# DLRM tower kernel: ten x0 slots with the product formed in place, shared id storage, and the dense tower cut into single matmuls across the steps

A Trainium2 kernel in raw Bass, reviewed for correctness before it was run.

## The reference

~~~python
import numpy as np
import jax
import jax.numpy as jnp
def _softmax(x, axis=-1):
    return jax.nn.softmax(x, axis=axis)
def _gelu(x):
    return jax.nn.gelu(x, approximate=True)
def _silu(x):
    return jax.nn.silu(x)
def _sigmoid(x):
    return jax.nn.sigmoid(x)
def _layernorm(x, axis=-1, eps=1e-05):
    m = jnp.mean(x, axis=axis, keepdims=True)
    v = jnp.var(x, axis=axis, keepdims=True)
    return (x - m) / jnp.sqrt(v + eps)
def _scatter_add(tgt, idx, src, axis=0):
    return tgt.at[idx].add(src)
def _segment_sum(src, seg, n):
    return jax.ops.segment_sum(src, seg, n)
kernel_name = 'mk_dlrm_tower_d1_rec_r8_2d8ee4'
def setup_inputs(seed: int=0):
    np.random.seed(seed)
    _w = jnp.asarray
    def _rec_inputs():
        import jax
        import jax.numpy as jnp
        _tk = jax.random.key(seed)
        dense_ctx = jax.random.normal(jax.random.fold_in(_tk, 190), (2048, 16), jnp.float32)
        ids = jnp.stack([jax.random.randint(jax.random.fold_in(_tk, 200 + f), (2048,), 0, v, jnp.int32) for f, v in enumerate([12500, 1250, 1250, 125000, 1000, 1250, 12500, 1000, 12500, 125000, 1000, 12500, 1250, 1000, 125000, 1000])], axis=1)
        tbl_0 = 0.05 * jax.random.normal(jax.random.fold_in(_tk, 500 + 0), (12500, 16), jnp.float32)
        tbl_1 = 0.05 * jax.random.normal(jax.random.fold_in(_tk, 500 + 1), (1250, 16), jnp.float32)
        tbl_2 = 0.05 * jax.random.normal(jax.random.fold_in(_tk, 500 + 2), (1250, 16), jnp.float32)
        tbl_3 = 0.05 * jax.random.normal(jax.random.fold_in(_tk, 500 + 3), (125000, 16), jnp.float32)
        tbl_4 = 0.05 * jax.random.normal(jax.random.fold_in(_tk, 500 + 4), (1000, 16), jnp.float32)
        tbl_5 = 0.05 * jax.random.normal(jax.random.fold_in(_tk, 500 + 5), (1250, 16), jnp.float32)
        tbl_6 = 0.05 * jax.random.normal(jax.random.fold_in(_tk, 500 + 6), (12500, 16), jnp.float32)
        tbl_7 = 0.05 * jax.random.normal(jax.random.fold_in(_tk, 500 + 7), (1000, 16), jnp.float32)
        tbl_8 = 0.05 * jax.random.normal(jax.random.fold_in(_tk, 500 + 8), (12500, 16), jnp.float32)
        tbl_9 = 0.05 * jax.random.normal(jax.random.fold_in(_tk, 500 + 9), (125000, 16), jnp.float32)
        tbl_10 = 0.05 * jax.random.normal(jax.random.fold_in(_tk, 500 + 10), (1000, 16), jnp.float32)
        tbl_11 = 0.05 * jax.random.normal(jax.random.fold_in(_tk, 500 + 11), (12500, 16), jnp.float32)
        tbl_12 = 0.05 * jax.random.normal(jax.random.fold_in(_tk, 500 + 12), (1250, 16), jnp.float32)
        tbl_13 = 0.05 * jax.random.normal(jax.random.fold_in(_tk, 500 + 13), (1000, 16), jnp.float32)
        tbl_14 = 0.05 * jax.random.normal(jax.random.fold_in(_tk, 500 + 14), (125000, 16), jnp.float32)
        tbl_15 = 0.05 * jax.random.normal(jax.random.fold_in(_tk, 500 + 15), (1000, 16), jnp.float32)
        _rk = jax.random.fold_in(_tk, 7)
        r_x0 = -0.000233584 + 0.999828 * jax.random.normal(jax.random.fold_in(_rk, 101), (2048, 39, 16), jnp.float32)
        W_top1 = 0.0606339 * jax.random.normal(jax.random.fold_in(_tk, 801), (272, 512), jnp.float32)
        W_top2 = 0.0441942 * jax.random.normal(jax.random.fold_in(_tk, 802), (512, 256), jnp.float32)
        W_top3 = 0.0625 * jax.random.normal(jax.random.fold_in(_tk, 803), (256, 1), jnp.float32)
        b_top1 = jnp.zeros((512,), jnp.float32)
        b_top2 = jnp.zeros((256,), jnp.float32)
        return (dense_ctx, ids, tbl_0, tbl_1, tbl_2, tbl_3, tbl_4, tbl_5, tbl_6, tbl_7, tbl_8, tbl_9, tbl_10, tbl_11, tbl_12, tbl_13, tbl_14, tbl_15, r_x0, W_top1, b_top1, W_top2, b_top2, W_top3)
    dense_ctx, ids, tbl_0, tbl_1, tbl_2, tbl_3, tbl_4, tbl_5, tbl_6, tbl_7, tbl_8, tbl_9, tbl_10, tbl_11, tbl_12, tbl_13, tbl_14, tbl_15, r_x0, W_top1, b_top1, W_top2, b_top2, W_top3 = _rec_inputs()
    def _L0_rec_setup():
        import jax, jax.numpy as jnp
        import numpy as np
        B, S, F, D, K = (1024, 16, 39, 16, 16)
        key = jax.random.key(seed)
        k1, k2, k3, k4, k5 = jax.random.split(key, 5)
        xl = jax.random.normal(k1, (B, S, D), dtype=jnp.float32)
        x0 = jax.random.normal(k2, (B, F, D), dtype=jnp.float32)
        w = jnp.broadcast_to(jnp.eye(D, dtype=jnp.float32), (K, D, D)) + 0.02 * jax.random.normal(k3, (K, D, D), dtype=jnp.float32)
        alpha = jnp.ones((S * F, K), dtype=jnp.float32) + 0.02 * jax.random.normal(k4, (S * F, K), dtype=jnp.float32)
        hv = jnp.ones((K, D, 1), dtype=jnp.float32) + 0.02 * jax.random.normal(k5, (K, D, 1), dtype=jnp.float32)
        return {'xl': xl, 'x0': x0, 'w': w, 'alpha': alpha, 'hv': hv}
    _L0_rec_all = _L0_rec_setup()
    _L0_rec_in = {k: v for k, v in _L0_rec_all.items() if k in ('w', 'alpha', 'hv')}
    del _L0_rec_all
    return {'dense_ctx': dense_ctx, 'ids': ids, 'tbl_0': tbl_0, 'tbl_1': tbl_1, 'tbl_2': tbl_2, 'tbl_3': tbl_3, 'tbl_4': tbl_4, 'tbl_5': tbl_5, 'tbl_6': tbl_6, 'tbl_7': tbl_7, 'tbl_8': tbl_8, 'tbl_9': tbl_9, 'tbl_10': tbl_10, 'tbl_11': tbl_11, 'tbl_12': tbl_12, 'tbl_13': tbl_13, 'tbl_14': tbl_14, 'tbl_15': tbl_15, 'r_x0': r_x0, 'W_top1': W_top1, 'b_top1': b_top1, 'W_top2': W_top2, 'b_top2': b_top2, 'W_top3': W_top3, 'L0_rec_w': _L0_rec_in['w'], 'L0_rec_alpha': _L0_rec_in['alpha'], 'L0_rec_hv': _L0_rec_in['hv']}
def reference(dense_ctx, ids, tbl_0, tbl_1, tbl_2, tbl_3, tbl_4, tbl_5, tbl_6, tbl_7, tbl_8, tbl_9, tbl_10, tbl_11, tbl_12, tbl_13, tbl_14, tbl_15, r_x0, W_top1, b_top1, W_top2, b_top2, W_top3, L0_rec_w, L0_rec_alpha, L0_rec_hv):
    import jax
    import jax.numpy as jnp
    def _L0_rec_ref(xl, x0, w, alpha, hv):
        import jax, jax.numpy as jnp
        import numpy as np
        B, S, F, D, K = (1024, 16, 39, 16, 16)
        b, s, d = xl.shape
        f = x0.shape[1]
        A = jnp.repeat(x0, s, axis=1)
        Bm = jnp.repeat(xl, f, axis=2).reshape(b, s * f, d)
        out = jnp.einsum('bnh,bnd,nk,khd,kd->bkh', A, Bm, alpha, w, hv[..., 0])
        return out
    e = jnp.stack([tbl_0[ids[:, 0]], tbl_1[ids[:, 1]], tbl_2[ids[:, 2]], tbl_3[ids[:, 3]], tbl_4[ids[:, 4]], tbl_5[ids[:, 5]], tbl_6[ids[:, 6]], tbl_7[ids[:, 7]], tbl_8[ids[:, 8]], tbl_9[ids[:, 9]], tbl_10[ids[:, 10]], tbl_11[ids[:, 11]], tbl_12[ids[:, 12]], tbl_13[ids[:, 13]], tbl_14[ids[:, 14]], tbl_15[ids[:, 15]]], axis=1)
    z = _L0_rec_ref(e, r_x0, L0_rec_w, L0_rec_alpha, L0_rec_hv)
    z = z.reshape(z.shape[0], -1)
    h = jnp.concatenate([z, dense_ctx], axis=1)
    h = jnp.maximum(h @ W_top1 + b_top1, 0.0)
    h = jnp.maximum(h @ W_top2 + b_top2, 0.0)
    y = h @ W_top3
    return y
_drawn_inputs = setup_inputs
def setup_inputs(seed=0):
    import zlib
    import numpy as np
    out = dict(_drawn_inputs(seed))
    spreads = {'b_top1': (0.0, 0.1), 'b_top2': (0.0, 0.1)}
    factors = {}
    for name, (base, spread) in spreads.items():
        noise = np.random.default_rng([zlib.crc32(name.encode()), seed]).standard_normal(out[name].shape)
        drawn = base * np.exp(spread * noise) if base else spread * noise
        out[name] = jnp.asarray(drawn.astype(out[name].dtype))
    for name, factor in factors.items():
        out[name] = (out[name] * factor).astype(out[name].dtype)
    return out
~~~

## The kernel before

This version passed the check below.

~~~python
from contextlib import ExitStack
import concourse.bass as bass
from concourse import mybir
B, F, S, D, K = 2048, 39, 16, 16, 16
P = 128
BT = 4
CH = BT * P
NCH = B // CH
FT = (F + 7) // 8
HP = D // 2
QH = HP // 2
HB = CH // 2
UNITS = 2 * FT
CW = 8
ZW = 2 * K
X_SLOTS = 5
VOCAB = [12500, 1250, 1250, 125000, 1000, 1250, 12500, 1000, 12500, 125000, 1000, 12500, 1250, 1000, 125000, 1000]
TP = 125
NEW = [[0, 1, 2, 3], [4, 5, 6], [7, 8, 9], [10, 11, 12, 13], [14, 15]]
PAIRS = [(1, 2), (4, 5), (7, 10), (13, 15)]
NP = len(PAIRS)
HOT = [7, 10, 13, 15, 4, 5, 1, 2]
HEAD_TABLES = list(PAIRS[0])
TABLES = HEAD_TABLES + [f for f in HOT if f not in HEAD_TABLES]
KT = {f: VOCAB[f] // TP for f in HOT}
KT_AT = {f: sum(KT[g] for g in TABLES[:n]) for n, f in enumerate(TABLES)}
KT_ALL = sum(KT.values())
HEAD = sum(KT[f] for f in HEAD_TABLES)
SIZES = [(0, 5, 8), (5, 8, 10)]
assert all(KT[f] == size for lo, hi, size in SIZES for f in HOT[lo:hi])
H1, H2 = 512, 256
def _windows():
    found = []
    for ft in range(FT):
        fs = range(8 * ft, min(8 * ft + 8, F))
        found.append(next((base, inner) for base in range(S * D) for inner in range(4, 9)
                          if all(0 <= 256 * f // F - (base + 13 * (f % 8 // 2) + inner * (f % 2))
                                 and (256 * f + 255) // F - (base + 13 * (f % 8 // 2) + inner * (f % 2)) < CW
                                 for f in fs)))
    return found
WINDOWS = _windows()
def window_start(f):
    base, inner = WINDOWS[f // 8]
    return base + 13 * (f % 8 // 2) + inner * (f % 2)
AT_IDENT, AT_H_MASK, AT_K_MASK, AT_ROW = 0, P, 3 * P, 3 * P + K
N_CONSTS = AT_ROW + len(SIZES)
EC = max(window_start(f) for f in range(8 * FT)) + CW
PAIRS_0 = {-1: [(0, 0), (0, 1)], 0: [(0, 2)], 1: [(0, 3)], 2: [(1, 0)], 3: [(1, 1)], 5: [(1, 2)], 6: [(1, 3)]}
WINS_0 = {-1: [(0, 0), (0, 1)], 1: [(0, 2)], 2: [(0, 3)], 3: [(0, 4)], 5: [(1, 0)], 6: [(1, 1)], 7: [(1, 2)],
          8: [(1, 3)], 9: [(1, 4)]}
PAIRS_N = {0: [(1, 0)], 2: [(1, 1)], 4: [(1, 2)], 5: [(1, 3)]}
WINS_N = {5: [(1, 0)], 6: [(1, 1)], 7: [(1, 2)], 8: [(1, 3)], 9: [(1, 4)]}
TOWER_STEPS = [[("layer1", 0), ("layer1", 1)], [("layer1", 2), ("layer1", 3)], [("layer2", 0)], [("layer2", 1)],
               [("layer3", 0)]]
def program(nc, t):
    fp32, bf16, fp16, i32 = mybir.dt.float32, mybir.dt.bfloat16, mybir.dt.float16, mybir.dt.int32
    ALU, ACT = mybir.AluOpType, mybir.ActivationFunctionType
    AX = mybir.AxisListType
    ctx = ExitStack()
    with ctx:
        def sb(name, shape, dt):
            return ctx.enter_context(nc.sbuf_tensor(name, shape, dt))
        def sem(name):
            return ctx.enter_context(nc.semaphore(name))
        banks = [ctx.enter_context(nc.psum_tensor(f"bank{n}", [P, 512], fp32)) for n in range(8)]
        z_bank, o_bank, v_bank, w_bank = banks[0:2], banks[2:4], banks[4], banks[5:8]
        consts = sb("consts", [P, N_CONSTS], fp32)
        ident = consts[:, AT_IDENT:AT_IDENT + P]
        h_mask = consts[:, AT_H_MASK:AT_H_MASK + 2 * P]
        k_mask = consts[:, AT_K_MASK:AT_K_MASK + K]
        alpha = sb("alpha", [P, FT, K], fp32)
        alpha_r = sb("alpha_r", [P, 2, FT, K], fp32)
        alpha_p = sb("alpha_p", [P, FT, 3, K], bf16)
        w_hv = sb("w_hv", [P, 2, D + 1], fp32)
        v_dk = sb("v_dk", [P, 2, D], fp32)
        v_diag = sb("v_diag", [P, 2, 2 * P], fp32)
        m_w = sb("m_w", [P, FT, 2 * P], fp32)
        table = sb("table", [TP, KT_ALL, D], fp32)
        parts = sb("parts", [TP, KT_ALL, 3, D], bf16)
        ids_all = sb("ids_all", [P, B // P, S], i32)
        ids_now = sb("ids_now", [P, BT, S], i32)
        ids_flat = sb("ids_flat", [P, S * B // P], i32)
        ids_half = sb("ids_half", [P, S * B // P], fp16)
        ids_b = sb("ids_b", [TP, len(HOT), B - CH], fp16)
        ids_b0 = sb("ids_b0", [TP, len(HOT), CH], fp16)
        onehot = sb("onehot", [TP, 2, max(KT.values()), CH], bf16)
        e = sb("e", [P, BT, EC], fp32)
        e_cols = sb("e_cols", [P, BT, FT * P], fp32)
        e_win = sb("e_win", [P, FT, CH], fp32)
        x0 = sb("x0", [P, X_SLOTS, HP * HB], fp32)
        prod = sb("prod", [P, 2, HP * HB], fp32)
        tower = sb("tower", [P, FT * D // 4 * P + FT * P], fp32)
        h1 = tower[:, 0:4 * HB].rearrange("p (a c) -> p a c", a=H1 // P)
        h2 = tower[:, 4 * HB:6 * HB].rearrange("p (a c) -> p a c", a=H2 // P)
        z_t = tower[:, 6 * HB:8 * HB].rearrange("p (a c) -> p a c", a=2)
        n_win = FT * D // 2 * P
        windows_c = tower[:, 0:n_win // 2].bitcast(bf16).rearrange("p (g d c) -> p g d c", g=FT, d=D // 2)
        ab = tower[:, n_win // 2:n_win // 2 + FT * P].rearrange("p (g c) -> p g c", g=FT)
        rest_1 = sb("rest_1", [TP, 2, HEAD, D], fp32)
        spare = x0[:, 3:5, :].rearrange("p a c -> p (a c)")
        n_rest = (KT_ALL - HEAD) * D
        rest = [spare[0:TP, n * n_rest:(n + 1) * n_rest].rearrange("p (k d) -> p k d", d=D) for n in range(2)]
        ab_t = spare[:, 2 * n_rest:2 * n_rest + FT * 2 * P].rearrange("p (g a c) -> p g a c", g=FT, a=2)
        w1_ctx = sb("w1_ctx", [D, H1 + B], fp32)
        w1_z = sb("w1_z", [P, 2, H1], fp32)
        w2 = sb("w2", [P, H1 // P, H2], fp32)
        b_w3 = sb("b_w3", [P, (H1 + 2 * H2) // P], fp32)
        b1, b2, w3 = b_w3[:, 0:H1 // P], b_w3[:, H1 // P:(H1 + H2) // P], b_w3[:, (H1 + H2) // P:]
        y_row = sb("y_row", [1, HB], fp32)
        in_ids = sem("in_ids")
        in_ids_flat = sem("in_ids_flat")
        ids_stored = sem("ids_stored")
        in_ids_b0 = [sem(f"in_ids_b0_{n}") for n in range(2)]
        in_ids_b = [sem(f"in_ids_b_{n}") for n in range(2)]
        ids_rel = sem("ids_rel")
        in_small = sem("in_small")
        in_alpha = sem("in_alpha")
        in_win = sem("in_win")
        in_table_1 = sem("in_table_1")
        in_tables = sem("in_tables")
        in_tower = sem("in_tower")
        in_x0 = [sem(f"in_x0_{slot}") for slot in range(X_SLOTS)]
        gathered = [sem(f"gathered_{g}") for g in range(FT)]
        y_stored = sem("y_stored")
        ids_cast = sem("ids_cast")
        padded = sem("padded")
        v_made = sem("v_made")
        v_spread = sem("v_spread")
        alpha_split = sem("alpha_split")
        alpha_rest = sem("alpha_rest")
        ab_summed = sem("ab_summed")
        ab_kept = sem("ab_kept")
        ab_turned = sem("ab_turned")
        ab_t_kept = sem("ab_t_kept")
        m_summed = sem("m_summed")
        m_kept = sem("m_kept")
        split_1 = sem("split_1")
        rest_1_made = sem("rest_1_made")
        split = sem("split")
        rest_made = sem("rest_made")
        ids_copied = sem("ids_copied")
        gathers_begun = sem("gathers_begun")
        hot_made = sem("hot_made")
        hot_used = sem("hot_used")
        rows_kept = sem("rows_kept")
        e_spread = sem("e_spread")
        win_turned = sem("win_turned")
        win_kept = sem("win_kept")
        prod_made = sem("prod_made")
        z_summed = sem("z_summed")
        z_kept = sem("z_kept")
        h1_summed = sem("h1_summed")
        h1_made = sem("h1_made")
        h2_summed = sem("h2_summed")
        h2_made = sem("h2_made")
        y_summed = sem("y_summed")
        y_kept = sem("y_kept")
        N_REST = len(HOT) - len(HEAD_TABLES)
        PER_CHUNK = [16 * BT * sum(f not in HOT for f in NEW[g]) for g in range(FT)]
        N_SMALL_LOADS, N_TOWER_LOADS = 2, 4
        def pairs_of(first, slot):
            return (PAIRS_0 if first else PAIRS_N).get(slot, [])
        def windows_of(first, slot):
            return (WINS_0 if first else WINS_N).get(slot, [])
        def group_of(f):
            return next(g for g in range(FT) if f in NEW[g])
        def pairs_before(g):
            return max(n + 1 for n, pair in enumerate(PAIRS) if any(group_of(f) <= g for f in pair))
        def spreads_that_read(g):
            return min(g + 1, FT - 1) + 1
        ab_bank = w_bank + o_bank
        turned_bank = [v_bank, z_bank[0], z_bank[1], w_bank[0], w_bank[1]]
        m_bank = [w_bank[2], w_bank[0], w_bank[1]]
        block = ctx.enter_context(nc.Block())
        @block.sync
        def _(sp):
            def load_x0(unit, slot):
                sp.dma_start(x0[:, slot, :], t["x0"][bass.ds(unit * 2 * CW, 2 * CW), :].unsqueeze(1).to_broadcast(
                    [2 * CW, CW, HP * HB])).then_inc(in_x0[slot], 16)
            def ids_to_all(out, fields, rows):
                return sp.dma_start(out, t["ids_half"][fields, rows].unsqueeze(0).to_broadcast(
                    [TP, fields.stop - fields.start, rows.stop - rows.start]))
            sp.dma_start(ids_flat[:], t["ids_t"].rearrange("f (a b) -> (f a) b", b=S * B // P)).then_inc(in_ids_flat, 16)
            sp.dma_start(ids_all[:], t["ids"].rearrange("(t p) f -> p t f", p=P)).then_inc(in_ids, 16)
            sp.dma_start(windows_c, t["windows_c"].bitcast(bf16)).then_inc(in_win, 16)
            sp.wait_ge(ids_stored, 16)
            ids_to_all(ids_b0[:, N_REST:, :], slice(N_REST, len(HOT)), slice(0, CH)).then_inc(in_ids_b0[0], 16)
            ids_to_all(ids_b0[:, 0:N_REST, :], slice(0, N_REST), slice(0, CH)).then_inc(in_ids_b0[1], 16)
            sp.wait_ge(gathered[0], PER_CHUNK[0])
            for unit in range(3):
                load_x0(unit, unit)
            ids_to_all(ids_b[:, :, 0:CH], slice(0, len(HOT)), slice(CH, 2 * CH)).then_inc(in_ids_b[0], 16)
            sp.wait_ge(split, 3)
            sp.wait_ge(m_summed, (FT + 1) // 2)
            for unit in range(3, X_SLOTS):
                load_x0(unit, unit)
            sp.dma_start(w1_z[:], t["w1_z"].rearrange("(a p) n -> p a n", p=P)).then_inc(in_tower, 16)
            sp.dma_start(w1_ctx[:], t["w1_ctx"]).then_inc(in_tower, 16)
            sp.dma_start(b_w3[:], t["b_w3"]).then_inc(in_tower, 16)
            sp.dma_start(w2[:], t["w2"].rearrange("(a p) n -> p a n", p=P)).then_inc(in_tower, 16)
            ids_to_all(ids_b[:, :, CH:], slice(0, len(HOT)), slice(2 * CH, B)).then_inc(in_ids_b[1], 16)
            def reload_x0(i, u):
                sp.wait_ge(prod_made, i * UNITS + u + 1)
                load_x0(i * UNITS + u + X_SLOTS, u % X_SLOTS)
            with sp.Fori(0, NCH - 1) as i:
                for u in range(UNITS):
                    reload_x0(i, u)
            for u in range(UNITS - X_SLOTS):
                reload_x0(NCH - 1, u)
        @block.gpsimd
        def _(pool):
            def gathers(g):
                for f in NEW[g]:
                    if f not in HOT:
                        for bt in range(BT):
                            nc.gpsimd.indirect_dma_start(
                                out=e[:, bt, f * D:(f + 1) * D], out_offset=None, in_=t[f"tbl_{f}"][:, :],
                                in_offset=bass.IndirectOffsetOnAxis(ap=ids_now[:, bt, f:f + 1], axis=0)
                            ).then_inc(gathered[g], 16)
            pool.wait_ge(in_ids, 16)
            nc.gpsimd.tensor_copy(ids_now[:], ids_all[:, 0:BT, :]).then_inc(ids_copied, 1)
            pool.wait_ge(ids_copied, 1)
            for g in range(FT):
                gathers(g)
            def chunk_gathers(c):
                for g in range(FT):
                    fields = slice(NEW[g][0], NEW[g][-1] + 1)
                    pool.wait_ge(gathered[g], c * PER_CHUNK[g])
                    pool.sem_inc(gathers_begun, 1)
                    nc.gpsimd.tensor_copy(ids_now[:, :, fields], ids_all[:, bass.ds(c * BT, BT), fields]).then_inc(ids_copied, 1)
                    pool.wait_ge(e_spread, (c - 1) * FT + spreads_that_read(g))
                    pool.sem_inc(gathers_begun, 1)
                    pool.wait_ge(ids_copied, (c - 1) * FT + g + 2)
                    pool.sem_inc(gathers_begun, 1)
                    gathers(g)
            chunk_gathers(1)
            with pool.Fori(2, NCH) as c:
                chunk_gathers(c)
        @block.vector
        def _(dve):
            def make_hot(i, first, c, n):
                pair = PAIRS[n]
                if (first, c, n) != (True, 0, 0):
                    dve.wait_ge(hot_used, (i + c) * NP + n)
                at = HOT.index(pair[0])
                if first and c == 0:
                    dve.wait_ge(ids_rel, 1 if n == 0 else 2)
                    ids = ids_b0[:, at:at + 2, :]
                else:
                    dve.wait_ge(ids_rel, 3 if first else 4)
                    ids = ids_b[:, at:at + 2, bass.ds((i + c - 1) * CH, CH)]
                for k in range(KT[pair[1]]):
                    lo = int(k >= KT[pair[0]])
                    last = nc.vector.tensor_scalar(onehot[:, lo:2, k, :], ids[:, lo:2, :], float(k), None, ALU.is_equal)
                last.then_inc(hot_made, 1)
            def keep_rows(i, first, c, n):
                dve.wait_ge(hot_used, (i + c) * NP + n + 1)
                if not (first and c == 0):
                    dve.wait_ge(e_spread, (i + c - 1) * FT + spreads_that_read(group_of(PAIRS[n][1])))
                for half, f in enumerate(PAIRS[n]):
                    parts_ps = o_bank[half][:, 0:BT * 3 * D].rearrange("p (b s d) -> p b d s", b=BT, s=3)
                    last = nc.vector.tensor_reduce(e[:, :, f * D:(f + 1) * D], parts_ps, AX.X, ALU.add)
                last.then_inc(rows_kept, 1)
            dve.wait_ge(in_ids_flat, 16)
            nc.vector.tensor_scalar(ids_half[:], ids_flat[:], 2048.0, None, ALU.min).then_inc(ids_cast, 1)
            nc.vector.memset(e[:, :, S * D:], 0.0).then_inc(padded, 1)
            dve.wait_ge(in_alpha, 16)
            for n in range(3):
                src = alpha[:] if n == 0 else alpha_r[:, n - 1, :, :]
                if n > 0:
                    dve.wait_ge(alpha_rest, n)
                nc.vector.tensor_copy(alpha_p[:, :, n, :], src).then_inc(alpha_split, 1)
                if n < 2:
                    dve.wait_ge(alpha_split, n + 1)
                    nc.vector.tensor_tensor(alpha_r[:, n, :, :], src, alpha_p[:, :, n, :], ALU.subtract).then_inc(alpha_rest, 1)
            dve.wait_ge(in_small, 16 * N_SMALL_LOADS)
            for a in range(2):
                last = nc.vector.tensor_scalar(v_dk[:, a, :], w_hv[:, a, 0:D], w_hv[:, a, D:D + 1], None, ALU.mult)
            last.then_inc(v_made, 1)
            dve.wait_ge(v_made, 1)
            for a in range(2):
                last = nc.vector.tensor_tensor(
                    v_diag[:, a, :].rearrange("p (g k h) -> p g k h", g=HP, k=K),
                    v_dk[:, a, :].rearrange("p (g h) -> p g h", g=HP).unsqueeze(2).to_broadcast([P, HP, K, 2]),
                    k_mask.unsqueeze(1).unsqueeze(3).to_broadcast([P, HP, K, 2]), ALU.mult)
            last.then_inc(v_spread, 1)
            dve.wait_ge(in_table_1, 16 * len(HEAD_TABLES))
            for n in range(3):
                src = table[:, 0:HEAD, :] if n == 0 else rest_1[:, n - 1, :, :]
                if n > 0:
                    dve.wait_ge(rest_1_made, n)
                nc.vector.tensor_copy(parts[:, 0:HEAD, n, :], src).then_inc(split_1, 1)
                if n < 2:
                    dve.wait_ge(split_1, n + 1)
                    nc.vector.tensor_tensor(rest_1[:, n, :, :], src, parts[:, 0:HEAD, n, :], ALU.subtract).then_inc(rest_1_made, 1)
            for ft in range(FT):
                dve.wait_ge(ab_summed, ft + 1)
                nc.vector.tensor_reduce(ab[:, ft, :].rearrange("p (d k) -> p d k", k=K),
                                        ab_bank[ft][:, 0:D // 2 * 3 * K].rearrange("p (d s k) -> p d k s", s=3, k=K),
                                        AX.X, ALU.add).then_inc(ab_kept, 1)
            def make_rest(n):
                dve.wait_ge(split, n + 1)
                if n == 1:
                    dve.wait_ge(rest_made, 1)
                nc.vector.tensor_tensor(rest[n], table[:, HEAD:, :] if n == 0 else rest[0], parts[:, HEAD:, n, :],
                                        ALU.subtract).then_inc(rest_made, 1)
            pending = []
            def keep_pending(i, first):
                while pending:
                    keep_rows(i, first, *pending.pop(0))
            def make_pairs(i, first, slot):
                for c, n in pairs_of(first, slot):
                    make_hot(i, first, c, n)
                    pending.append((c, n))
            def cut_m(n):
                dve.wait_ge(m_summed, n + 1)
                groups = min(2, FT - 2 * n)
                nc.vector.tensor_tensor(m_w[:, 2 * n:2 * n + groups, :],
                                        m_bank[n][:, 0:groups * 2 * P].rearrange("p (a c) -> p a c", a=groups),
                                        h_mask.unsqueeze(1).to_broadcast([P, groups, 2 * P]), ALU.mult).then_inc(m_kept, 1)
            make_rest(0)
            make_hot(0, True, 0, 0)
            make_rest(1)
            keep_rows(0, True, 0, 0)
            cut_m(0)
            make_hot(0, True, 0, 1)
            cut_m(1)
            cut_m(2)
            keep_rows(0, True, 0, 1)
            def chunk_units(i, first, more):
                for u in range(UNITS):
                    ft = u % FT
                    dve.wait_ge(in_x0[u % X_SLOTS], i * 32 + 16 * (u // X_SLOTS + 1))
                    if u < FT:
                        dve.wait_ge(win_kept, i * FT + ft + 1)
                    if not first or u >= 2:
                        dve.wait_ge(z_summed, i * UNITS + u - 1)
                    nc.vector.tensor_tensor(
                        prod[:, u % 2, :].rearrange("p (q b) -> p q b", q=HP),
                        x0[:, u % X_SLOTS, :].rearrange("p (q b) -> p q b", q=HP),
                        e_win[:, ft, u // FT * HB:(u // FT + 1) * HB].unsqueeze(1).to_broadcast([P, HP, HB]),
                        ALU.mult).then_inc(prod_made, 1)
                    if more:
                        keep_pending(i, first)
                        make_pairs(i, first, u)
                assert not pending
            chunk_units(0, True, True)
            with dve.Fori(1, NCH - 1) as i:
                chunk_units(i, False, True)
            chunk_units(NCH - 1, False, False)
        @block.scalar
        def _(act):
            act.dma_start(alpha[:], t["alpha"].rearrange("(g p) k -> p g k", p=P)).then_inc(in_alpha, 16)
            act.wait_ge(ids_cast, 1)
            act.dma_start(t["ids_half"].rearrange("f (a b) -> (f a) b", b=S * B // P), ids_half[:]).then_inc(ids_stored, 16)
            act.dma_start(consts[:], t["consts"]).then_inc(in_small, 16)
            act.dma_start(w_hv[:], t["w_hv"].rearrange("(a p) h -> p a h", p=P)).then_inc(in_small, 16)
            def load_table(f):
                return act.dma_start(table[:, KT_AT[f]:KT_AT[f] + KT[f], :], t[f"tbl_{f}"].rearrange("(p k) d -> p k d", p=TP))
            for f in HEAD_TABLES:
                load_table(f).then_inc(in_table_1, 16)
            for f in TABLES[len(HEAD_TABLES):]:
                load_table(f).then_inc(in_tables, 16)
            def from_first_row(ids, lo, hi):
                for m, (a, b, _) in enumerate(SIZES):
                    a, b = max(a, lo), min(b, hi)
                    if a < b:
                        last = nc.scalar.activation(ids[:, a:b, :], ids[:, a:b, :], ACT.Identity,
                                                    bias=consts[0:TP, AT_ROW + m:AT_ROW + m + 1])
                last.then_inc(ids_rel, 1)
            act.wait_ge(in_small, 16 * N_SMALL_LOADS)
            act.wait_ge(in_ids_b0[0], 16)
            from_first_row(ids_b0, N_REST, len(HOT))
            act.wait_ge(in_tables, 16 * N_REST)
            nc.scalar.copy(parts[:, HEAD:, 0, :], table[:, HEAD:, :]).then_inc(split, 1)
            for ft in range(FT):
                act.wait_ge(ab_turned, ft + 1)
                src = turned_bank[ft][:, 0:2 * CW * CW].rearrange("p (m c) -> p m c", c=CW)
                nc.scalar.copy(ab_t[:, ft, :, :].rearrange("p s (f h c) -> p (s f) h c", h=2, c=CW),
                               src.unsqueeze(2).to_broadcast([P, 2 * 8, 2, CW])).then_inc(ab_t_kept, 1)
                if ft == 2:
                    act.wait_ge(in_ids_b0[1], 16)
                    from_first_row(ids_b0, 0, N_REST)
            for n in range(2):
                act.wait_ge(rest_made, n + 1)
                nc.scalar.copy(parts[:, HEAD:, n + 1, :], rest[n]).then_inc(split, 1)
            def spread_e(i, first, c, ft):
                act.wait_ge(rows_kept, (i + c) * NP + pairs_before(ft))
                act.wait_ge(gathered[ft], (i + (c + 1)) * PER_CHUNK[ft])
                if first and c == 0:
                    act.wait_ge(padded, 1)
                else:
                    act.wait_ge(win_turned, (i + c - 1) * FT + ft + 1)
                base, inner = WINDOWS[ft]
                for lo in range(2):
                    for bt in range(BT):
                        src = bass.AP(e, bt * EC + base + inner * lo, [[BT * EC, P], [13, 4], [0, 2], [1, CW]])
                        dst = bass.AP(e_cols, bt * FT * P + ft * P + 2 * CW * lo,
                                      [[BT * FT * P, P], [4 * CW, 4], [CW, 2], [1, CW]])
                        last = nc.scalar.copy(dst, src)
                last.then_inc(e_spread, 1)
            def keep_windows(i, first, c, ft):
                act.wait_ge(win_turned, (i + c) * FT + ft + 1)
                if not (first and c == 0):
                    act.wait_ge(prod_made, (i + c - 1) * UNITS + FT + ft + 1)
                nc.scalar.copy(e_win[:, ft, :], v_bank[:]).then_inc(win_kept, 1)
            for c, ft in WINS_0[-1]:
                spread_e(0, True, c, ft)
                keep_windows(0, True, c, ft)
            def tower_step(n, step):
                layer, m = step
                if layer == "layer1":
                    act.wait_ge(h1_summed, n * (H1 // P) + m + 1)
                    nc.scalar.activation(h1[:, m, :], w_bank[m % 3][:, 0:HB], ACT.Relu, bias=b1[:, m:m + 1]).then_inc(h1_made, 1)
                elif layer == "layer2":
                    act.wait_ge(h2_summed, n * (H2 // P) + m + 1)
                    nc.scalar.activation(h2[:, m, :], w_bank[m + 1][:, 0:HB], ACT.Relu, bias=b2[:, m:m + 1]).then_inc(h2_made, 1)
                else:
                    act.wait_ge(y_summed, n + 1)
                    nc.scalar.copy(y_row[:], w_bank[0][0:1, 0:HB]).then_inc(y_kept, 1)
                    act.wait_ge(y_kept, n + 1)
                    act.dma_start(t["out"][bass.ds(n, 1), :], y_row[:]).then_inc(y_stored, 16)
            def chunk_rest(i, first, more):
                def windows(slot):
                    for c, ft in windows_of(first, slot):
                        if c == 0:
                            spread_e(i, first, c, ft)
                        keep_windows(i, first, c, ft)
                    for c, ft in windows_of(first, slot + 1):
                        if c == 1:
                            spread_e(i, first, c, ft)
                for u in range(UNITS):
                    if more:
                        windows(u)
                    if first and u in (0, 5):
                        act.wait_ge(in_ids_b[u // 5], 16)
                        from_first_row(ids_b[:, :, 0:CH] if u == 0 else ids_b[:, :, CH:], 0, len(HOT))
                    half, step = divmod(u, FT)
                    now = 2 * i + half
                    if step == FT - 1:
                        act.wait_ge(z_summed, i * UNITS + u + 1)
                        for a in range(2):
                            nc.scalar.copy(z_t[:, a, :], z_bank[a][:, 0:HB]).then_inc(z_kept, 1)
                    if first and u == FT:
                        act.wait_ge(in_tower, 16 * N_TOWER_LOADS)
                    if u >= FT or not first:
                        if step == FT - 1 and not (first and half == 1):
                            act.wait_ge(y_stored, (now - 1) * 16)
                        for piece in TOWER_STEPS[step]:
                            tower_step(now - 1, piece)
            chunk_rest(0, True, True)
            with act.Fori(1, NCH - 1) as i:
                chunk_rest(i, False, True)
            chunk_rest(NCH - 1, False, False)
            act.wait_ge(y_stored, 16 * (2 * NCH - 1))
            for piece in sum(TOWER_STEPS, []):
                tower_step(2 * NCH - 1, piece)
            act.wait_ge(y_stored, 16 * 2 * NCH)
        @block.tensor
        def _(pe):
            def table_rows(i, first, pairs):
                for c, n in pairs:
                    pe.wait_ge(hot_made, (i + c) * NP + n + 1)
                    if (first, c, n) != (True, 0, 0):
                        pe.wait_ge(rows_kept, (i + c) * NP + n)
                    for half, f in enumerate(PAIRS[n]):
                        for bt in range(BT):
                            for k in range(KT[f]):
                                last = nc.tensor.matmul(o_bank[half][:, bt * 3 * D:(bt + 1) * 3 * D],
                                                        onehot[:, half, k, bt * P:(bt + 1) * P],
                                                        parts[:, KT_AT[f] + k, :, :].rearrange("p s d -> p (s d)"),
                                                        start=k == 0, stop=k == KT[f] - 1)
                    last.then_inc(hot_used, 1)
            def turn_windows(i, first, wins):
                for c, ft in wins:
                    pe.wait_ge(e_spread, (i + c) * FT + ft + 1)
                    if (first, c, ft) != (True, 0, 0):
                        pe.wait_ge(win_kept, (i + c) * FT + ft)
                    for bt in range(BT):
                        last = nc.tensor.transpose(v_bank[:, bt * P:(bt + 1) * P], e_cols[:, bt, ft * P:(ft + 1) * P], ident)
                    last.then_inc(win_turned, 1)
            pe.wait_ge(alpha_split, 3)
            pe.wait_ge(in_win, 16)
            for ft in range(FT):
                for d in range(D // 2):
                    last = nc.tensor.matmul(ab_bank[ft][:, d * 3 * K:(d + 1) * 3 * K], windows_c[:, ft, d, :],
                                            alpha_p[:, ft, :, :].rearrange("p s k -> p (s k)"), start=True, stop=True)
                last.then_inc(ab_summed, 1)
            pe.wait_ge(in_small, 16 * N_SMALL_LOADS)
            for ft in range(FT):
                pe.wait_ge(ab_kept, ft + 1)
                nc.tensor.transpose(turned_bank[ft][:, 0:P], ab[:, ft, :], ident).then_inc(ab_turned, 1)
            pe.wait_ge(v_spread, 1)
            def sum_m(n):
                for ft in range(2 * n, min(2 * n + 2, FT)):
                    pe.wait_ge(ab_t_kept, min(ft + 2, FT))
                    at = ft % 2 * 2 * P
                    for a in range(2):
                        last = nc.tensor.matmul(m_bank[n][:, at:at + 2 * P], ab_t[:, ft, a, :], v_diag[:, a, :],
                                                start=a == 0, stop=a == 1)
                last.then_inc(m_summed, 1)
            sum_m(0)
            pe.wait_ge(split_1, 3)
            table_rows(0, True, PAIRS_0[-1][:1])
            sum_m(1)
            sum_m(2)
            turn_windows(0, True, WINS_0[-1][:1])
            pe.wait_ge(split, 3)
            table_rows(0, True, PAIRS_0[-1][1:])
            turn_windows(0, True, WINS_0[-1][1:])
            pe.wait_ge(m_kept, (FT + 1) // 2)
            def contract(i, first, u):
                half, ft = divmod(u, FT)
                pe.wait_ge(prod_made, i * UNITS + u + 1)
                for hp in range(HP):
                    a, q = divmod(hp, QH)
                    if ft == 0 and q == 0 and not (first and half == 0):
                        pe.wait_ge(z_kept, (2 * i + half - 1) * 2 + a + 1)
                    last = nc.tensor.matmul(z_bank[a][q * ZW:(q + 1) * ZW, 0:HB], m_w[:, ft, hp * ZW:(hp + 1) * ZW],
                                            prod[:, u % 2, hp * HB:(hp + 1) * HB], start=ft == 0, stop=ft == FT - 1)
                last.then_inc(z_summed, 1)
            def tower_step(n, step, first=False):
                layer, m = step
                if layer == "layer1":
                    if m == 0:
                        pe.wait_ge(z_kept, 2 * n + 2)
                        if not first:
                            pe.wait_ge(y_kept, n)
                    if m == 3:
                        pe.wait_ge(h1_made, n * (H1 // P) + 1)
                    out = w_bank[m % 3][:, 0:HB]
                    for k in range(2):
                        nc.tensor.matmul(out, w1_z[:, k, m * P:(m + 1) * P], z_t[:, k, :], start=k == 0, stop=False)
                    nc.tensor.matmul(out, w1_ctx[:, m * P:(m + 1) * P], w1_ctx[:, bass.ds(H1 + n * HB, HB)],
                                     start=False, stop=True).then_inc(h1_summed, 1)
                elif layer == "layer2":
                    for k in range(H1 // P):
                        if m == 0:
                            pe.wait_ge(h1_made, n * (H1 // P) + max(k, 2) + 1)
                        last = nc.tensor.matmul(w_bank[m + 1][:, 0:HB], w2[:, k, m * P:(m + 1) * P], h1[:, k, :],
                                                start=k == 0, stop=k == H1 // P - 1)
                    last.then_inc(h2_summed, 1)
                else:
                    for k in range(H2 // P):
                        pe.wait_ge(h2_made, n * (H2 // P) + k + 1)
                        last = nc.tensor.matmul(w_bank[0][0:1, 0:HB], w3[:, k:k + 1], h2[:, k, :],
                                                start=k == 0, stop=k == H2 // P - 1)
                    last.then_inc(y_summed, 1)
            def chunk_all(i, first, more):
                for u in range(UNITS):
                    half, step = divmod(u, FT)
                    contract(i, first, u)
                    if more:
                        turn_windows(i, first, windows_of(first, u))
                        table_rows(i, first, pairs_of(first, u))
                    if u >= FT or not first:
                        if first and u == FT:
                            pe.wait_ge(in_tower, 16 * N_TOWER_LOADS)
                        for piece in TOWER_STEPS[step]:
                            tower_step(2 * i + half - 1, piece, first=first)
            chunk_all(0, True, True)
            with pe.Fori(1, NCH - 1) as i:
                chunk_all(i, False, True)
            chunk_all(NCH - 1, False, False)
            for piece in sum(TOWER_STEPS, []):
                tower_step(2 * NCH - 1, piece)
def _constants():
    import numpy as np
    part = np.arange(P)
    windows_c = np.zeros((P, FT, D // 2, 2, 8, CW), np.uint16)
    for f in range(F):
        for g in range(256):
            j, d = divmod(g, D)
            windows_c[(f % 8) * 16 + j, f // 8, d // 2, d % 2, f % 8, (256 * f + g) // F - window_start(f)] = 0x3F80
    h_mask = ((part[:, None] // CW) % 2 == np.arange(2 * P)[None, :] % 2).astype(np.float32)
    k_mask = (part[:, None] % K == np.arange(K)[None, :]).astype(np.float32)
    first_row = -part[:, None] * np.array([size for _, _, size in SIZES], np.float32)
    return {"windows_c": windows_c.reshape(P, FT, D // 2, P),
            "consts": np.concatenate([np.eye(P, dtype=np.float32), h_mask, k_mask, first_row], axis=1, dtype=np.float32)}
def kernel(**inputs):
    import numpy as np
    import concourse.bacc as bacc
    from concourse.bass_utils import run_bass_kernel_spmd
    a = {name: np.asarray(value) for name, value in inputs.items()}
    w1 = a["W_top1"]
    x0 = np.concatenate([a["r_x0"], np.zeros((B, 8 * FT - F, D), np.float32)], axis=1)
    x0 = x0.reshape(2 * NCH, HB, FT, 8, HP, 2).transpose(0, 2, 3, 5, 4, 1)
    arrays = _constants()
    arrays.update({f"tbl_{f}": a[f"tbl_{f}"] for f in range(S)})
    arrays.update({
        "ids": a["ids"], "ids_t": a["ids"].T[HOT + [f for f in range(S) if f not in HOT]],
        "x0": x0.reshape(NCH * UNITS * 2 * CW, HP * HB),
        "alpha": np.concatenate([a["L0_rec_alpha"], np.zeros((P * FT - S * F, K), np.float32)]),
        "w_hv": np.concatenate([a["L0_rec_w"].transpose(2, 0, 1), a["L0_rec_hv"].transpose(1, 0, 2)], axis=2)
                .reshape(D // 2, 2, K, D + 1).transpose(1, 0, 2, 3).reshape(D * K, D + 1),
        "w1_z": w1[0:K * D].reshape(K, HP, 2, H1).transpose(1, 0, 2, 3).reshape(K * D, H1),
        "w1_ctx": np.concatenate([w1[K * D:], a["dense_ctx"].T], axis=1), "w2": a["W_top2"],
        "b_w3": np.concatenate([a["b_top1"].reshape(H1 // P, P), a["b_top2"].reshape(H2 // P, P),
                                a["W_top3"].reshape(H2 // P, P)]).T,
    })
    arrays = {f"{name}_dram": np.ascontiguousarray(value) for name, value in arrays.items()}
    nc = bacc.Bacc("TRN2", target_bir_lowering=False, num_devices=1)
    t = {name.removesuffix("_dram"): nc.dram_tensor(name, value.shape, mybir.dt.from_np(value.dtype), kind="ExternalInput").ap()
         for name, value in arrays.items()}
    t["ids_half"] = nc.dram_tensor("ids_half_dram", (S, B), mybir.dt.float16).ap()
    out = nc.dram_tensor("out_dram", (B, 1), mybir.dt.float32, kind="ExternalOutput").ap()
    t["out"] = out.rearrange("(c b) o -> c (b o)", c=2 * NCH)
    program(nc, t)
    return run_bass_kernel_spmd(nc, [arrays], core_ids=[0]).results[0]["out_dram"]
~~~

## The change

The change gives every unit of a chunk its own x0 slot and multiplies by the embedding window in place. The separate product buffer goes, and the Vector engine can run up to a chunk ahead of the tensor engine. To pay for the space, the first chunk's ids share the storage that later holds the last chunk's ids, and ids are loaded chunk by chunk. The tower's 22 matmuls are spread more evenly over the five steps of each half, and layer 2 starts as soon as its bank and inputs are ready.

~~~diff
--- before.py
+++ after.py
@@ -12,9 +12,8 @@
 HB = CH // 2
 UNITS = 2 * FT
 CW = 8
 ZW = 2 * K
-X_SLOTS = 5
 VOCAB = [12500, 1250, 1250, 125000, 1000, 1250, 12500, 1000, 12500, 125000, 1000, 12500, 1250, 1000, 125000, 1000]
 TP = 125
 NEW = [[0, 1, 2, 3], [4, 5, 6], [7, 8, 9], [10, 11, 12, 13], [14, 15]]
 PAIRS = [(1, 2), (4, 5), (7, 10), (13, 15)]
@@ -49,10 +48,12 @@
 WINS_0 = {-1: [(0, 0), (0, 1)], 1: [(0, 2)], 2: [(0, 3)], 3: [(0, 4)], 5: [(1, 0)], 6: [(1, 1)], 7: [(1, 2)],
           8: [(1, 3)], 9: [(1, 4)]}
 PAIRS_N = {0: [(1, 0)], 2: [(1, 1)], 4: [(1, 2)], 5: [(1, 3)]}
 WINS_N = {5: [(1, 0)], 6: [(1, 1)], 7: [(1, 2)], 8: [(1, 3)], 9: [(1, 4)]}
-TOWER_STEPS = [[("layer1", 0), ("layer1", 1)], [("layer1", 2), ("layer1", 3)], [("layer2", 0)], [("layer2", 1)],
-               [("layer3", 0)]]
+_MATMULS = [("layer1", m, k) for m in range(H1 // P) for k in range(3)] + \
+           [("layer2", m, k) for m in range(H2 // P) for k in range(H1 // P)] + [("layer3", 0, k) for k in range(H2 // P)]
+TOWER_STEPS = [_MATMULS[0:5], _MATMULS[5:9], _MATMULS[9:14], _MATMULS[14:18], _MATMULS[18:]]
+LAST_INPUT = {"layer1": 2, "layer2": H1 // P - 1, "layer3": H2 // P - 1}
 def program(nc, t):
     fp32, bf16, fp16, i32 = mybir.dt.float32, mybir.dt.bfloat16, mybir.dt.float16, mybir.dt.int32
     ALU, ACT = mybir.AluOpType, mybir.ActivationFunctionType
     AX = mybir.AxisListType
@@ -80,16 +81,15 @@
         ids_all = sb("ids_all", [P, B // P, S], i32)
         ids_now = sb("ids_now", [P, BT, S], i32)
         ids_flat = sb("ids_flat", [P, S * B // P], i32)
         ids_half = sb("ids_half", [P, S * B // P], fp16)
-        ids_b = sb("ids_b", [TP, len(HOT), B - CH], fp16)
-        ids_b0 = sb("ids_b0", [TP, len(HOT), CH], fp16)
+        ids_b = sb("ids_b", [TP, len(HOT), (NCH - 1) * CH], fp16)
+        ids_b0 = ids_b[:, :, (NCH - 2) * CH:]
         onehot = sb("onehot", [TP, 2, max(KT.values()), CH], bf16)
         e = sb("e", [P, BT, EC], fp32)
         e_cols = sb("e_cols", [P, BT, FT * P], fp32)
         e_win = sb("e_win", [P, FT, CH], fp32)
-        x0 = sb("x0", [P, X_SLOTS, HP * HB], fp32)
-        prod = sb("prod", [P, 2, HP * HB], fp32)
+        x0 = sb("x0", [P, UNITS, HP * HB], fp32)
         tower = sb("tower", [P, FT * D // 4 * P + FT * P], fp32)
         h1 = tower[:, 0:4 * HB].rearrange("p (a c) -> p a c", a=H1 // P)
         h2 = tower[:, 4 * HB:6 * HB].rearrange("p (a c) -> p a c", a=H2 // P)
         z_t = tower[:, 6 * HB:8 * HB].rearrange("p (a c) -> p a c", a=2)
@@ -110,17 +110,17 @@
         in_ids = sem("in_ids")
         in_ids_flat = sem("in_ids_flat")
         ids_stored = sem("ids_stored")
         in_ids_b0 = [sem(f"in_ids_b0_{n}") for n in range(2)]
-        in_ids_b = [sem(f"in_ids_b_{n}") for n in range(2)]
+        in_ids_b = [sem(f"in_ids_b_{n}") for n in range(1, NCH)]
         ids_rel = sem("ids_rel")
         in_small = sem("in_small")
         in_alpha = sem("in_alpha")
         in_win = sem("in_win")
         in_table_1 = sem("in_table_1")
         in_tables = sem("in_tables")
         in_tower = sem("in_tower")
-        in_x0 = [sem(f"in_x0_{slot}") for slot in range(X_SLOTS)]
+        in_x0 = [sem(f"in_x0_{slot}") for slot in range(UNITS)]
         gathered = [sem(f"gathered_{g}") for g in range(FT)]
         y_stored = sem("y_stored")
         ids_cast = sem("ids_cast")
         padded = sem("padded")
@@ -188,26 +188,35 @@
             ids_to_all(ids_b0[:, 0:N_REST, :], slice(0, N_REST), slice(0, CH)).then_inc(in_ids_b0[1], 16)
             sp.wait_ge(gathered[0], PER_CHUNK[0])
             for unit in range(3):
                 load_x0(unit, unit)
-            ids_to_all(ids_b[:, :, 0:CH], slice(0, len(HOT)), slice(CH, 2 * CH)).then_inc(in_ids_b[0], 16)
             sp.wait_ge(split, 3)
             sp.wait_ge(m_summed, (FT + 1) // 2)
-            for unit in range(3, X_SLOTS):
+            for unit in range(3, 5):
                 load_x0(unit, unit)
-            sp.dma_start(w1_z[:], t["w1_z"].rearrange("(a p) n -> p a n", p=P)).then_inc(in_tower, 16)
-            sp.dma_start(w1_ctx[:], t["w1_ctx"]).then_inc(in_tower, 16)
-            sp.dma_start(b_w3[:], t["b_w3"]).then_inc(in_tower, 16)
-            sp.dma_start(w2[:], t["w2"].rearrange("(a p) n -> p a n", p=P)).then_inc(in_tower, 16)
-            ids_to_all(ids_b[:, :, CH:], slice(0, len(HOT)), slice(2 * CH, B)).then_inc(in_ids_b[1], 16)
-            def reload_x0(i, u):
-                sp.wait_ge(prod_made, i * UNITS + u + 1)
-                load_x0(i * UNITS + u + X_SLOTS, u % X_SLOTS)
+            def load_ids(chunk):
+                at = (chunk - 1) * CH
+                ids_to_all(ids_b[:, :, at:at + CH], slice(0, len(HOT)), slice(at + CH, at + 2 * CH)).then_inc(in_ids_b[chunk - 1], 16)
+            for unit in range(5, UNITS):
+                sp.wait_ge(prod_made, unit - 4)
+                load_x0(unit, unit)
+                if unit == 5:
+                    load_ids(1)
+                elif unit == 6:
+                    sp.dma_start(w1_z[:], t["w1_z"].rearrange("(a p) n -> p a n", p=P)).then_inc(in_tower, 16)
+                    sp.dma_start(w1_ctx[:], t["w1_ctx"]).then_inc(in_tower, 16)
+                elif unit == 7:
+                    sp.dma_start(b_w3[:], t["b_w3"]).then_inc(in_tower, 16)
+                    sp.dma_start(w2[:], t["w2"].rearrange("(a p) n -> p a n", p=P)).then_inc(in_tower, 16)
+                elif unit == 8:
+                    load_ids(2)
+                else:
+                    sp.wait_ge(hot_made, NP)
+                    load_ids(3)
             with sp.Fori(0, NCH - 1) as i:
                 for u in range(UNITS):
-                    reload_x0(i, u)
-            for u in range(UNITS - X_SLOTS):
-                reload_x0(NCH - 1, u)
+                    sp.wait_ge(z_summed, i * UNITS + u + 1)
+                    load_x0((i + 1) * UNITS + u, u)
         @block.gpsimd
         def _(pool):
             def gathers(g):
                 for f in NEW[g]:
@@ -246,9 +255,9 @@
                 if first and c == 0:
                     dve.wait_ge(ids_rel, 1 if n == 0 else 2)
                     ids = ids_b0[:, at:at + 2, :]
                 else:
-                    dve.wait_ge(ids_rel, 3 if first else 4)
+                    dve.wait_ge(ids_rel, (i + c) + 2)
                     ids = ids_b[:, at:at + 2, bass.ds((i + c - 1) * CH, CH)]
                 for k in range(KT[pair[1]]):
                     lo = int(k >= KT[pair[0]])
                     last = nc.vector.tensor_scalar(onehot[:, lo:2, k, :], ids[:, lo:2, :], float(k), None, ALU.is_equal)
@@ -329,17 +338,14 @@
             keep_rows(0, True, 0, 1)
             def chunk_units(i, first, more):
                 for u in range(UNITS):
                     ft = u % FT
-                    dve.wait_ge(in_x0[u % X_SLOTS], i * 32 + 16 * (u // X_SLOTS + 1))
+                    dve.wait_ge(in_x0[u], (i + 1) * 16)
                     if u < FT:
                         dve.wait_ge(win_kept, i * FT + ft + 1)
-                    if not first or u >= 2:
-                        dve.wait_ge(z_summed, i * UNITS + u - 1)
+                    unit = x0[:, u, :].rearrange("p (q b) -> p q b", q=HP)
                     nc.vector.tensor_tensor(
-                        prod[:, u % 2, :].rearrange("p (q b) -> p q b", q=HP),
-                        x0[:, u % X_SLOTS, :].rearrange("p (q b) -> p q b", q=HP),
-                        e_win[:, ft, u // FT * HB:(u // FT + 1) * HB].unsqueeze(1).to_broadcast([P, HP, HB]),
+                        unit, unit, e_win[:, ft, u // FT * HB:(u // FT + 1) * HB].unsqueeze(1).to_broadcast([P, HP, HB]),
                         ALU.mult).then_inc(prod_made, 1)
                     if more:
                         keep_pending(i, first)
                         make_pairs(i, first, u)
@@ -407,9 +413,11 @@
             for c, ft in WINS_0[-1]:
                 spread_e(0, True, c, ft)
                 keep_windows(0, True, c, ft)
             def tower_step(n, step):
-                layer, m = step
+                layer, m, k = step
+                if k < LAST_INPUT[layer]:
+                    return
                 if layer == "layer1":
                     act.wait_ge(h1_summed, n * (H1 // P) + m + 1)
                     nc.scalar.activation(h1[:, m, :], w_bank[m % 3][:, 0:HB], ACT.Relu, bias=b1[:, m:m + 1]).then_inc(h1_made, 1)
                 elif layer == "layer2":
@@ -431,11 +439,12 @@
                             spread_e(i, first, c, ft)
                 for u in range(UNITS):
                     if more:
                         windows(u)
-                    if first and u in (0, 5):
-                        act.wait_ge(in_ids_b[u // 5], 16)
-                        from_first_row(ids_b[:, :, 0:CH] if u == 0 else ids_b[:, :, CH:], 0, len(HOT))
+                    if first and u in (1, 4, 6):
+                        chunk = (1, 4, 6).index(u) + 1
+                        act.wait_ge(in_ids_b[chunk - 1], 16)
+                        from_first_row(ids_b[:, :, (chunk - 1) * CH:chunk * CH], 0, len(HOT))
                     half, step = divmod(u, FT)
                     now = 2 * i + half
                     if step == FT - 1:
                         act.wait_ge(z_summed, i * UNITS + u + 1)
@@ -516,37 +525,35 @@
                     a, q = divmod(hp, QH)
                     if ft == 0 and q == 0 and not (first and half == 0):
                         pe.wait_ge(z_kept, (2 * i + half - 1) * 2 + a + 1)
                     last = nc.tensor.matmul(z_bank[a][q * ZW:(q + 1) * ZW, 0:HB], m_w[:, ft, hp * ZW:(hp + 1) * ZW],
-                                            prod[:, u % 2, hp * HB:(hp + 1) * HB], start=ft == 0, stop=ft == FT - 1)
+                                            x0[:, u, hp * HB:(hp + 1) * HB], start=ft == 0, stop=ft == FT - 1)
                 last.then_inc(z_summed, 1)
             def tower_step(n, step, first=False):
-                layer, m = step
+                layer, m, k = step
                 if layer == "layer1":
-                    if m == 0:
+                    if (m, k) == (0, 0):
                         pe.wait_ge(z_kept, 2 * n + 2)
                         if not first:
                             pe.wait_ge(y_kept, n)
-                    if m == 3:
+                    if (m, k) == (3, 0):
                         pe.wait_ge(h1_made, n * (H1 // P) + 1)
-                    out = w_bank[m % 3][:, 0:HB]
-                    for k in range(2):
-                        nc.tensor.matmul(out, w1_z[:, k, m * P:(m + 1) * P], z_t[:, k, :], start=k == 0, stop=False)
-                    nc.tensor.matmul(out, w1_ctx[:, m * P:(m + 1) * P], w1_ctx[:, bass.ds(H1 + n * HB, HB)],
-                                     start=False, stop=True).then_inc(h1_summed, 1)
+                    if k < 2:
+                        w, x = w1_z[:, k, m * P:(m + 1) * P], z_t[:, k, :]
+                    else:
+                        w, x = w1_ctx[:, m * P:(m + 1) * P], w1_ctx[:, bass.ds(H1 + n * HB, HB)]
+                    out, summed = w_bank[m % 3][:, 0:HB], h1_summed
                 elif layer == "layer2":
-                    for k in range(H1 // P):
-                        if m == 0:
-                            pe.wait_ge(h1_made, n * (H1 // P) + max(k, 2) + 1)
-                        last = nc.tensor.matmul(w_bank[m + 1][:, 0:HB], w2[:, k, m * P:(m + 1) * P], h1[:, k, :],
-                                                start=k == 0, stop=k == H1 // P - 1)
-                    last.then_inc(h2_summed, 1)
+                    if m == 0:
+                        pe.wait_ge(h1_made, n * (H1 // P) + max(k + 1, 2))
+                    out, w, x, summed = w_bank[m + 1][:, 0:HB], w2[:, k, m * P:(m + 1) * P], h1[:, k, :], h2_summed
                 else:
-                    for k in range(H2 // P):
-                        pe.wait_ge(h2_made, n * (H2 // P) + k + 1)
-                        last = nc.tensor.matmul(w_bank[0][0:1, 0:HB], w3[:, k:k + 1], h2[:, k, :],
-                                                start=k == 0, stop=k == H2 // P - 1)
-                    last.then_inc(y_summed, 1)
+                    pe.wait_ge(h2_made, n * (H2 // P) + k + 1)
+                    out, w, x, summed = w_bank[0][0:1, 0:HB], w3[:, k:k + 1], h2[:, k, :], y_summed
+                done = k == LAST_INPUT[layer]
+                last = nc.tensor.matmul(out, w, x, start=k == 0, stop=done)
+                if done:
+                    last.then_inc(summed, 1)
             def chunk_all(i, first, more):
                 for u in range(UNITS):
                     half, step = divmod(u, FT)
                     contract(i, first, u)
~~~

## The check

The check is the build for the chip, then a run in the instruction-level simulator with its race detector on. The run must end, and the outputs must be finite and agree with the reference within bounds. The ways it can end:

A. it passes
B. a data race: two accesses to the same memory (SBUF, PSUM or DRAM) that nothing orders, a PSUM bank conflict among them
C. a semaphore race: a wait that different increments can meet, or an increment or clear that is not ordered with a wait and can change what the wait sees
D. deadlock or hang: instructions wait on each other for ever, whether the build finds the cycle, the simulator stops, or the run times out
E. NaN or inf turns up in an output or on the way
F. wrong values: finite, but they differ from the reference by more than the check allows
G. a read of memory that was never written or still holds another tile's data, or an access out of bounds
H. the build refuses the kernel: no space, an operand or instruction that the hardware rules do not allow, or a check of the builder such as low-precision accumulation
I. the chip stops the program with an error

## The review, before the run

**x0 slots.** Slot `u` cycles through DMA load, in-place product on DVE, PE read, and reload.
- DVE waits `in_x0[u]` at `(i + 1) * 16`. Each slot gets one prologue load and three reloads, so it reaches 64, which chunk 3 needs.
- PE waits `prod_made` at `i * UNITS + u + 1`.
- SP waits `z_summed` at `i * UNITS + u + 1` before `load_x0((i + 1) * UNITS + u, u)`. That wait covers PE's reads and, through `prod_made`, DVE's write. The removed DVE wait on `z_summed` is therefore not needed.
- The last reload is unit 39, rows 624 to 639 of 640.
- Each slot semaphore has one DMA in flight at a time.

**Startup alias.** `spare` is still `x0[:, 3:5, :]`. Units 3 and 4 load only after `split` 3 and `m_summed` 3. Slots 5 to 9 have no earlier user.

**e_win.** `keep_windows` still waits `prod_made` through unit `FT + ft` of the previous chunk. DVE running ahead does not break this.

**ids_b0 inside ids_b.** This is the place that deserves the least trust. Columns 1024 to 1535 hold chunk 0's ids first and chunk 3's ids later.
- ACT's rewrites of chunk 0 reach DVE through `ids_rel` 1 and 2. DVE's reads end at pair (0, 3), the fourth `hot_made`. SP does `sp.wait_ge(hot_made, NP)` before `load_ids(3)`, so the overwrite follows every old read and write.
- Pairs are made in the order (0,0), (0,1), (0,2), (0,3), (1,0), so a count of 4 is unambiguous.
- `ids_rel` reaches 3, 4 and 5 for chunks 1, 2 and 3, and DVE waits `(i + c) + 2`, the same numbers.
- DVE may read chunk 2 through `bass.ds` while ACT rewrites chunk 3. The bytes are disjoint: columns 512 to 1023 against 1024 to 1535. Only a detector that widened the dynamic slice to the whole tensor would object.

**Progress.**
- ACT's slot 1 needs `load_ids(1)`, issued after `prod_made` 1.
- Slot 4 needs `load_ids(2)`, after `prod_made` 4.
- Slot 6 needs `load_ids(3)`, after `prod_made` 5 and `hot_made` 4.
- DVE reaches each count without the ids being waited for. Pair (1,0) at DVE slot 2 needs ACT's slot 1, which needs `rows_kept` 3 from DVE slot 1.
- The tower loads follow `prod_made` 2 and 3, well before the `in_tower` waits at slot 5. All four loads remain, matching 64.

**Tower steps.** The slices hold 5, 4, 5, 4 and 4 matmuls, 22 in all.
- `w_bank[1]`: layer 1 `m=1` stays open from step 0 into step 1, while the work between uses only the z, v and o banks. Layer 2 `m=0` enters it after `max(k + 1, 2)`, so ACT has read `m=1`. The same wait covers h1 pieces 0 to 3.
- `w_bank[2]`: layer 2 `m=1` follows `h1_made` 4.
- `w_bank[0]`: `m=3` waits for the first `h1_made`. Layer 3 follows `h1_made` 4, and the next tower waits `y_kept`.
- ACT acts only at `LAST_INPUT`, the same matmul that carries the increment, so there are still 4, 2 and 1 increments per tower.
- Cross-waits reach back to the same step or an earlier one. Layer 3 `k=1` waits for ACT's second h2 piece in step 4, and that piece needs only a matmul PE has already issued.
- `z_t` is last read in step 2. It is rewritten after step 4's `z_summed`, which follows in PE order.

**Space.** x0 is 81,920 bytes per partition and ids_b is 24,576. All tensors sum to about 211,000. The Trainium skill's SBUF page gives about 208 KiB usable, which is 212,992. It fits with under 2 KiB to spare.

**Numerics and operands.** Products and accumulation order are unchanged. The in-place fp32 `tensor_tensor` has identical input and output patterns, and all its operands start at partition 0.

A: 87%, B: 4%, C: 1%, D: 2%, E: 0.5%, F: 1.5%, G: 1%, H: 2.5%, I: 0.5%

Forecast: A

## The result

The version passed the check.

## Why

The version passed, so the orderings below held under the race detector in the run. The counts come from the code.

**x0 slots.** Each slot is written by a DMA, rewritten by the Vector engine, read by the tensor engine and loaded again.
- The Vector engine waits `dve.wait_ge(in_x0[u], (i + 1) * 16)`. The tensor engine waits `prod_made` at `i * UNITS + u + 1`.
- The reload waits `sp.wait_ge(z_summed, i * UNITS + u + 1)`. That count is reached only after the matmuls that read the slot.
- The old reload waited on `prod_made`, which was enough while the matmuls read `prod`. Kept here, it would have let the DMA overwrite products the tensor engine was still reading.
- Dropping the Vector engine's `z_summed` wait is safe, because the reload that feeds `in_x0[u]` already sits behind `z_summed`.
- The counts close. Each slot gets one first load and three reloads, so its semaphore ends at 64, the value chunk 3 waits for.

**Shared id columns.** `ids_b0 = ids_b[:, :, (NCH - 2) * CH:]` is columns 1024 to 1535, chunk 3's place.
- Chunk 0's last reader is pair (0, 3), the fourth `hot_made`.
- `sp.wait_ge(hot_made, NP)` stands before `load_ids(3)`. The earlier version issued its load of chunks 2 and 3 with no such wait. On shared storage that would have been a race.
- `sp.wait_ge(prod_made, unit - 4)` at unit 9 also waits for a Vector instruction later than that pair. Whether it would have been enough alone is not run.
- `ids_rel` rises 1, 2 for chunk 0 and 3, 4, 5 for chunks 1 to 3, which matches `(i + c) + 2`. The old constant 4 would not by itself have waited for chunk 3's first-row shift. By the code, the Vector engine's `win_kept` wait at slot 0 of chunk 2 also comes after that shift, since the Scalar engine reaches that count in slot 5 of chunk 1.

**Startup alias.** `spare` still covers slots 3 and 4. Both load after `split` 3 and `m_summed` 3, the last uses of `rest` and `ab_t`. Slots 5 to 9 alias nothing.

**Tower.** The five slices hold 5, 4, 5, 4 and 4 matmuls, 22 in all.
- Accumulation groups now stay open across steps in `w_bank[1]` and `w_bank[2]`. Between those steps the tensor engine writes only the z, v and o banks.
- Layer 2 `m=0` reuses the bank of layer 1 `m=1`. `max(k + 1, 2)` makes its first matmul wait until the Scalar engine has read that bank. A bare `k + 1` would have allowed an overwrite under that read.
- The increment sits on the matmul with `k == LAST_INPUT[layer]`. The Scalar engine acts on the same tuple, so both sides count 4, 2 and 1 per tower.

**Progress.** Every id load waits on counts that are reached without those ids. The tightest is chunk 1: the Vector engine wants it at slot 2, and the Scalar engine shifts it in slot 1, after `load_ids(1)`, which follows `prod_made` 1.

**Space.** The tensors sum to about 211,000 bytes per partition, 81,920 of them x0. A separate 8,192-byte `ids_b0` would have made it about 219,000.

The evidence does not settle which waits are redundant, since no run with one removed is shown. It also says nothing of speed.

## On a chip

Nothing shown ran on a chip. By the Trainium skill's PSUM page, two engines on the same bank and quadrant raise an error that arbitration does not prevent; by the code the semaphores keep such pairs apart, and the simulator's race detector let the run pass, but no chip run shows that or the real timing of the longer-open tower groups.

## The review in hindsight

The forecast was right. The deciding steps were following each x0 slot through `z_summed`, and placing the overwrite of the shared ids after the fourth `hot_made`. Both were settled by counting, and the review marked the id alias as the place to trust least.

Two small gaps remain. The review did not close the reuse of `h1` and `h2`, although layer 2's last reads of `h1` now fall in step 4. They are safe because the next tower's activations wait for sums that the tensor engine issues after those reads. The space total was also stated with only two of its terms. It is right, but a margin under 2 KiB deserves the list.

The doubt about a detector widening the dynamic id slice did not materialise.

## What to carry to other kernels

When an in-place update removes an intermediate buffer, check that the reload waits for the last reads of the result on every engine, and not just for the instruction that formed it. When two loads come to share storage, find every engine's last access to the old contents and check that the new load waits for each. When accumulation groups are cut into pieces, list for each bank who else writes it while the group is open, and who must have read it before the next group starts. The Trainium skill's DMA page asks for one semaphore per in-flight slot, which the ten `in_x0` semaphores follow.
